# A change to a kernel

A Trainium2 kernel in raw Bass. Each change is traced through the code before it is run; then its result is given, and at the end why.

## The inputs

From the reference program:

~~~python
kernel_name = 'mk_conv_seq_d2_conv_nhwc384_r4_8acd6d'
~~~

The reference program's inputs, by name, type and shape:

~~~text
x: float32 [16, 16, 16, 96]
L0_conv_n1_g: float32 [96]
L0_conv_n1_b: float32 [96]
L0_conv_w_in: float32 [96, 192]
L0_conv_b_in: float32 [192]
L0_conv_k_conv: float32 [3, 3, 1, 192]
L0_conv_on_g: float32 [192]
L0_conv_on_b: float32 [192]
L0_conv_w_out: float32 [192, 96]
L0_conv_b_out: float32 [96]
L0_conv_n2_g: float32 [96]
L0_conv_n2_b: float32 [96]
L0_conv_w1: float32 [96, 384]
L0_conv_b1: float32 [384]
L0_conv_w2: float32 [384, 96]
L0_conv_b2: float32 [96]
L1_conv_norm1_scale: float32 [96]
L1_conv_norm1_bias: float32 [96]
L1_conv_Wu: float32 [96, 96]
L1_conv_bu: float32 [96]
L1_conv_Wg: float32 [96, 96]
L1_conv_bg: float32 [96]
L1_conv_A: float32 [96, 96]
L1_conv_norm2_scale: float32 [96]
L1_conv_norm2_bias: float32 [96]
L1_conv_mlp_w1: float32 [96, 384]
L1_conv_mlp_b1: float32 [384]
L1_conv_mlp_w2: float32 [384, 96]
L1_conv_mlp_b2: float32 [96]
~~~

## The kernel

This version passes the check below. Parts that the changes do not touch are left out, as marked.

~~~python
from contextlib import ExitStack
import concourse.bass as bass
from concourse import mybir
F32 = mybir.dt.float32
F32R = mybir.dt.float32r
ALU = mybir.AluOpType
ACT = mybir.ActivationFunctionType
IMAGES, SIDE, D = 16, 16, 96
INNER, HIDDEN, STEPS = 2 * D, 4 * D, 8
DECAY, GAIN = 0.6, 0.4
P = 128
TOKENS = SIDE * SIDE
TILES = IMAGES // 2
TILE = 2 * TOKENS
CHUNKS = TILE // P
HB = INNER - P
HJ = HIDDEN // P
ROW = SIDE + 1
IMG = ROW * ROW
LEAD = ROW + 1
TAPS = [(dy, dx) for dy in (-1, 0, 1) for dx in (-1, 0, 1)]
EPS0, EPS1 = 1e-5, 1e-6
COLS = (["n1_g", "n1_b", "b_inA", "b_inB"] + [f"kA{t}" for t in range(9)] + [f"kB{t}" for t in range(9)]
# ... lines 24 to 28 left out
def tile_known(t):
    return not isinstance(t, int) or 0 <= t < TILES
def is_last(t):
    return isinstance(t, int) and t == TILES - 1
def wait(engine, sem, count):
    if not isinstance(count, int) or count > 0:
        engine.wait_ge(sem, count)
def build(nc, x, cols_d, rows_d, w0_d, w1_d, mix_d, ident_d, out):
    x_d = x.rearrange("(t i p) f -> t p i f", i=2, p=P)
    out_d = out.rearrange("(t i p) f -> t p i f", i=2, p=P)
    with ExitStack() as ctx:
        def sb(name, cols, dt=F32, rows=P):
            return ctx.enter_context(nc.sbuf_tensor(name, [rows, cols], dt))
        def sem(name):
            return ctx.enter_context(nc.semaphore(name))
        bank = [ctx.enter_context(nc.psum_tensor(f"bank{b}", [P, 512], F32)) for b in range(8)]
# ... lines 45 to 60 left out
        B = {n: bias[:, k:k + 1] for k, n in enumerate(
            ["inA", "inB", "b1_0", "b1_1", "b1_2", "m1_0", "m1_1", "m1_2", "u", "u_neg_half", "g_half", "v_half"])}
        def col(name, n=P):
            k = COLS.index(name)
            return cols[0:n, k:k + 1]
# ... lines 66 to 71 left out
        power, minus, eps0, eps1 = (sb(n, 4) for n in ("power", "minus", "eps0", "eps1"))
        xn1, xn2, xn3, xn4 = (sb(f"xn{k}", CHUNKS * D) for k in (1, 2, 3, 4))
        xc1, xc2, xc3, xc4 = (sb(f"xc{k}", TILE) for k in (1, 2, 3, 4))
        xh1, xh2, xh3, xh4 = (sb(f"xh{k}", TILE, F32R) for k in (1, 2, 3, 4))
        xl1, xl2, xl3, xl4 = (sb(f"xl{k}", TILE, F32R) for k in (1, 2, 3, 4))
        SPAN_A, SPAN_B = LEAD + 2 * IMG + LEAD, LEAD + IMG + LEAD
        pA, pB = sb("pA", SPAN_A), sb("pB", SPAN_B)
# ... lines 79 to 87 left out
        s = {n: sem(n) for n in (
# ... lines 89 to 93 left out
            "hid_psum", "gelu_done", "w2_done", "x3_ready",
            "bn3_step", "mv3_ready", "ln3_step", "xn3_ready", "tr3_done", "x3_split", "x3_lo", "ugv_psum",
            "ugv_ready", "bits_set", "seeded", "step_done", "q_ready", "h8_ready", "trh_done", "x4_ready",
            "bn4_step", "mv4_ready", "ln4_step", "xn4_ready", "x4b_ready", "tr4_done", "x4_split", "x4_lo",
            "hid1_psum", "gelu1_done", "m2_done", "y_ready", "y_stored")}
        block = ctx.enter_context(nc.Block())
        def x_tile(t):
            return x_all[:, bass.ts(t, CHUNKS * D)]
        def half(h):
            return slice(h * TOKENS, (h + 1) * TOKENS)
        def rec(k, h):
            return bank[REC_BANK[2 * h + k % 2]][0:D, 0:TOKENS]
# ... lines 106 to 119 left out
        def tap_views(k):
            dy, dx = TAPS[k]
            at = LEAD + dy * ROW + dx
            shifted = (pA[:, at:at + (2 * SIDE + 1) * ROW], pB[:, at:at + SIDE * ROW])
            return [(acc[:, :].rearrange("c (r w) -> c r w", w=SIDE),
                     src.rearrange("c (r w) -> c r w", w=ROW)[:, :, 0:SIDE])
                    for acc, src in zip((cA, cB), shifted)]
# ... lines 127 to 131 left out
            def load_x(t):
                sp.wait_ge(s["x_loaded"], 16 * t)
                sp.dma_start(x_tile(t).rearrange("p (i f) -> p i f", i=2), x_d[t]).then_inc(s["x_loaded"], 16)
# ... lines 135 to 147 left out
        def _(pool):
# ... lines 149 to 154 left out
            def split_low(lo, v, hi):
                return pool.tensor_tensor(lo[0:D, :], v[0:D, :], hi[0:D, :].bitcast(F32), ALU.subtract)
            def inverse_std(rs, mv, eps, step, done):
                pool.tensor_tensor(rs[:, :], mv[:, 1:8:2], eps[:, :], ALU.add).then_inc(step, 1)
                pool.wait_ge(step, done + 1)
                pool.tensor_tensor(rs[:, :], rs[:, :], power[:, :], ALU.pow).then_inc(step, 1)
            def minus_mean(ng, mv, step):
                pool.tensor_tensor(ng[:, :], mv[:, 0:8:2], minus[:, :], ALU.mult).then_inc(step, 1)
            def normalize(xn, v, ng, rs, ready):
                for k in range(CHUNKS):
                    pool.tensor_scalar(xn[:, k * D:(k + 1) * D], v[:, k * D:(k + 1) * D], ng[:, k:k + 1],
                                       rs[:, k:k + 1], ALU.add, ALU.mult).then_inc(ready, 1)
            def add_row(res, v, row, ready):
                pool.tensor_tensor(res.rearrange("p (k c) -> p k c", c=D),
                                   v.rearrange("p (k c) -> p k c", c=D),
                                   row.unsqueeze(1).broadcast_to([P, CHUNKS, D]), ALU.add).then_inc(ready, 1)
            def body0(i):
# ... lines 172 to 197 left out
                if tile_known(c):
                    pool.wait_ge(s["x_loaded"], 16 * c + 16)
                    if isinstance(i, int) and i == 0:
                        pool.wait_ge(s["prep"], PREP_BROW)
                    wait(pool, s["x2_ready"], 4 * c)
# ... lines 203 to 205 left out
            def ln3_std(n):
                if tile_known(n):
                    pool.wait_ge(s["mv3_ready"], 4 * n + 4)
                    wait(pool, s["xn3_ready"], 4 * n)
                    inverse_std(rs3, mv3, eps1, s["ln3_step"], 2 * n)
            def ln3_low(f):
                if tile_known(f):
                    pool.wait_ge(s["x3_split"], 2 * f + 2)
                    wait(pool, s["ugv_psum"], 3 * f)
                    split_low(xl3, xc3, xh3).then_inc(s["x3_lo"], 1)
            def head(i):
                if i == TILES - 2:
                    ln3_std(0)
                if i == TILES - 1:
                    ln3_low(0)
                if i == TILES:
                    ln3_std(1)
            def body1(i):
                n, f, m = i + 2, i + 1, i - 1
                if tile_known(m):
                    pool.wait_ge(s["mv4_ready"], 4 * m + 4)
                    wait(pool, s["xn4_ready"], 4 * m)
                    inverse_std(rs4, mv4, eps1, s["ln4_step"], 2 * m)
                ln3_std(n)
                ln3_low(f)
                if tile_known(m):
                    wait(pool, s["y_ready"], m)
                    add_row(x4b[:, :], x4[:, :], rows[:, 2 * D:3 * D], s["x4b_ready"])
                if tile_known(m) and not is_last(m):
                    pool.wait_ge(s["x4_split"], 2 * m + 2)
                    wait(pool, s["hid1_psum"], 3 * m)
                    split_low(xl4, xc4, xh4).then_inc(s["x4_lo"], 1)
            run(pool, body0, body1, head)
        @block.scalar
        def _(act):
# ... lines 241 to 243 left out
            def split_high(xc, xh, src, done):
                act.activation(xc, src, ACT.Copy).then_inc(done, 1)
                act.activation(xh, src, ACT.Copy).then_inc(done, 1)
            def gelu0(g, banks):
                wait(act, s["w2_done"], g)
                for j in range(HJ):
                    act.wait_ge(s["hid_psum"], 3 * g + j + 1)
                    act.activation(hid[:, j * TILE:(j + 1) * TILE], bank[banks[j]][:, :], ACT.Gelu,
                                   bias=B[f"b1_{j}"]).then_inc(s["gelu_done"], 1)
            def split3(f):
                if tile_known(f):
                    act.wait_ge(s["tr3_done"], f + 1)
                    wait(act, s["x3_lo"], f)
                    wait(act, s["ugv_psum"], 3 * f)
                    split_high(xc3[0:D, :], xh3[0:D, :], bank[T_BANK][0:D, :], s["x3_split"])
            def normalize1(n):
                if not tile_known(n):
                    return
                act.wait_ge(s["ln1_step"], 4 * n + 4)
                act.wait_ge(s["x_loaded"], 16 * n + 16)
                wait(act, s["trx_done"], n)
                xt = x_tile(n)
                for k in range(CHUNKS):
                    act.activation(xn1[:, k * D:(k + 1) * D], xt[:, k * D:(k + 1) * D], ACT.Identity,
                                   bias=ng1[:, k:k + 1], scale=rs1[:, k:k + 1]).then_inc(s["xn1_ready"], 1)
            def padded_images(f):
                if not tile_known(f):
                    return
                act.wait_ge(s["p_psum"], 2 * f + 2)
                if isinstance(f, int) and f == 0:
                    act.wait_ge(s["pads_zero"], 4)
                    act.wait_ge(s["prep"], PREP_BIAS0)
# ... lines 276 to 287 left out
            def body0(i):
                n, f, m, g = i + 2, i + 1, i - 1, i - 2
                if tile_known(m):
                    for k in range(2):
# ... lines 292 to 294 left out
                        act.activation(local[:, k * 384:(k + 1) * 384], bank[4 + k][:, 0:384],
                                       ACT.Copy).then_inc(s["local_ready"], 1)
                if isinstance(i, int) and i == TILES:
                    split3(0)
                if tile_known(f):
# ... lines 300 to 317 left out
                if tile_known(m):
# ... lines 319 to 321 left out
                    act.activation(mcB[:, :], bank[5][:, 0:TOKENS], ACT.Copy).then_inc(s["mc_ready"], 1)
                first_w_in = isinstance(i, int) and i == -1
                if first_w_in:
                    padded_images(f)
                else:
                    normalize1(n)
                if tile_known(g) and not is_last(g):
                    gelu0(g, (6, 7, 6))
                if not first_w_in:
                    padded_images(f)
                else:
                    normalize1(n)
            def body1(i):
                f, c, m, g = i + 1, i, i - 1, i - 2
                def seed(k):
                    if tile_known(c):
                        if isinstance(i, int) and i == 0 and k < 2:
                            act.wait_ge(s["bits_set"], 2 * k + 2)
                        for h in range(2):
                            if k != 1:
                                wait(act, s["q_ready"], QS * c + (2 * k - 2 + h if k else h - 1))
                            act.activation(rec(k, h), vh[0:D, half(h)], ACT.Copy).then_inc(s["seeded"], 1)
                def gelu(j):
                    if tile_known(g):
                        if j == 0:
                            wait(act, s["m2_done"], g)
                        act.wait_ge(s["hid1_psum"], 3 * g + j + 1)
                        act.activation(hid1[:, j * TILE:(j + 1) * TILE], bank[M1_BANK[j]][:, :],
                                       ACT.Gelu_apprx_tanh, bias=B[f"m1_{j}"]).then_inc(s["gelu1_done"], 1)
                if tile_known(c):
                    act.wait_ge(s["ugv_psum"], 3 * c + 1)
                    wait(act, s["seeded"], 14 * c)
                    act.activation(vh[0:D, :], bank[V_BANK][0:D, :], ACT.Identity,
                                   bias=B["v_half"][0:D]).then_inc(s["ugv_ready"], 1)
                    act.wait_ge(s["ugv_psum"], 3 * c + 2)
                    wait(act, s["q_ready"], QS * c)
                    act.activation(th[0:D, :], bank[G_BANK][0:D, :], ACT.Tanh, bias=B["g_half"][0:D],
                                   scale=0.5).then_inc(s["ugv_ready"], 1)
                    act.wait_ge(s["ugv_ready"], 3 * c + 1)
                seed(0)
                if tile_known(c):
                    act.wait_ge(s["ugv_psum"], 3 * c + 3)
                    wait(act, s["h8_ready"], c)
                    act.activation(nu[0:D, :], bank[U_BANK][0:D, :], ACT.Identity, bias=B["u_neg_half"][0:D],
                                   scale=-0.5).then_inc(s["ugv_ready"], 1)
                seed(1)
                if isinstance(i, int) and i == 0:
                    seed(2)
                    gelu0(TILES - 1, M1_BANK)
                    act.preload_act_table(ACT.Gelu_apprx_tanh)
                else:
                    gelu(0)
                    gelu(1)
                    seed(2)
                    gelu(2)
                seed(3)
                split3(f)
                seed(4)
                seed(5)
                if tile_known(m):
                    act.wait_ge(s["tr4_done"], m + 1)
                    wait(act, s["x4_lo"], m)
                    wait(act, s["hid1_psum"], 3 * m)
                    split_high(xc4[0:D, :], xh4[0:D, :], bank[T_BANK][0:D, :], s["x4_split"])
                seed(6)
            act.preload_act_table(ACT.Gelu)
            run(act, body0, body1)
        @block.vector
        def _(dve):
            def stats(st, mv, chunk, step, ready, t, between):
                for k in range(CHUNKS):
                    dve.bn_stats(st[:, 6 * k:6 * k + 6], chunk(k)).then_inc(step, 1)
                between(0)
                dve.wait_ge(step, 4 * t + 4)
                between(1)
                for k in range(CHUNKS):
                    dve.bn_aggr(mv[:, 2 * k:2 * k + 2], st[:, 6 * k:6 * k + 6]).then_inc(ready, 1)
            count = [0]
            def prep(instruction):
                count[0] += 1
                instruction.then_inc(s["prep"], 1)
                return count[0]
            def prep_now():
                return count[0]
            def split_weight(v, hi, lo, width, done):
                dve.wait_ge(s["prep"], done)
                high = prep(dve.tensor_copy(hi[0:D, 0:width], v[0:D, 0:width]))
                dve.wait_ge(s["prep"], high)
                return prep(dve.tensor_tensor(lo[0:D, 0:width], v[0:D, 0:width],
                                              hi[0:D, 0:width].bitcast(F32), ALU.subtract))
            def w0s(name, n=P):
                return w0[0:n, W0[name][0]:W0[name][1]]
            def w1s(name, n=P):
                return w1[0:n, W1[name][0]:W1[name][1]]
            def scaled(res, v, factor, scale2=None):
                return prep(dve.tensor_scalar(res, v, factor, scale2, ALU.mult, ALU.bypass if scale2 is None else ALU.mult))
            def setup_w_in():
                dve.wait_ge(s["cols_loaded"], 16)
                dve.wait_ge(s["w0_loaded"], 16)
                done = scaled(wi_f[0:D, :], w0s("w_in", D), col("n1_g", D))
                done = split_weight(wi_f, wi_h, wi_l, 384, done)
                assert done == PREP_WIN
# ... lines 424 to 441 left out
                for res, v, lo, hi in ((woA, woA_f, 0, P), (woB0, woB_f, 0, HB), (woB1, woB_f, HB, P)):
                    done = prep(dve.scalar_tensor_tensor(out=res[lo:hi, :], in0=bank[6][lo:hi, 0:D],
                                                         scalar=-1.0 / INNER, in1=v[lo:hi, :],
                                                         op0=ALU.mult, op1=ALU.add))
                assert done == PREP_WOC
                done = scaled(w1_f[0:D, :], w0s("w1", D), col("n2_g", D))
                done = split_weight(w1_f, w1_h, w1_l, 384, done)
                assert done == PREP_W1
            def setup1():
                dve.wait_ge(s["w1_loaded"], 16)
                prep(dve.tensor_tensor(a_i[0:D, :], w1s("A", D), ident[0:D, 0:D], ALU.subtract))
                done = scaled(a_half[0:D, :], w1s("A", D), 0.5)
                dve.wait_ge(s["prep_psum"], 4)
                done = prep(dve.tensor_copy(wuT[0:D, :], bank[7][0:D, 0:D]))
                assert done == PREP_WUT
                dve.wait_ge(s["prep_psum"], 5)
                bu = prep(dve.tensor_tensor(B["u"][0:D], bank[6][0:D, 0:1], col("bu", D), ALU.add))
                assert bu == PREP_BU
                prep(dve.tensor_tensor(B["g_half"][0:D], bank[6][0:D, 1:2], col("bg", D), ALU.add))
                for j in range(HJ):
                    prep(dve.tensor_tensor(B[f"m1_{j}"], bank[6][:, 2 + j:3 + j], col(f"m1_{j}"), ALU.add))
                assert prep_now() == PREP_BG + HJ
            def setup2():
                dve.wait_ge(s["prep"], PREP_BG)
                scaled(B["u_neg_half"][0:D], B["u"][0:D], -0.5)
                scaled(B["g_half"][0:D], B["g_half"][0:D], 0.5)
                scaled(w3_f[0:D, 0:2 * D], w1[0:D, 0:2 * D], col("s3", D))
                dve.wait_ge(s["prep_psum"], 6)
                done = scaled(w3_f[0:D, 2 * D:3 * D], bank[7][0:D, P:P + D], col("s3", D), 0.5)
                split_weight(w3_f, w3_h, w3_l, 3 * D, done)
                scaled(B["v_half"][0:D], bank[7][0:D, 2 * P:2 * P + 1], 0.5)
                done = scaled(m1_f[0:D, :], w1s("m1", D), col("s4", D))
                done = split_weight(m1_f, m1_h, m1_l, 384, done)
                assert done == PREP_ALL
            def residual3(e, psum):
                dve.wait_ge(s["x2b_ready"], e + 1)
                dve.wait_ge(s["w2_done"], e + 1)
                dve.tensor_tensor(x_tile(e), psum[:, 0:384], x_tile(e), ALU.add).then_inc(s["x3_ready"], 1)
            def normalize(xn, v, mv, rs, ready):
                for k in range(CHUNKS):
                    dve.tensor_scalar(xn[:, k * D:(k + 1) * D], v[:, k * D:(k + 1) * D],
                                      mv[:, 2 * k:2 * k + 1], rs[:, k:k + 1],
                                      ALU.subtract, ALU.mult).then_inc(ready, 1)
            def ln3_stats(n, between=lambda h: None):
                dve.wait_ge(s["x3_ready"], n + 1)
                wait(dve, s["ln3_step"], 2 * n)
                wait(dve, s["xn3_ready"], 4 * n)
                xt = x_tile(n)
                stats(st3, mv3, lambda k: xt[:, k * D:(k + 1) * D], s["bn3_step"], s["mv3_ready"], n, between)
            def ln3_normalize(n):
                if tile_known(n):
                    dve.wait_ge(s["ln3_step"], 2 * n + 2)
                    wait(dve, s["tr3_done"], n)
                    normalize(xn3, x_tile(n), mv3, rs3, s["xn3_ready"])
            def head(i):
                if i == TILES - 2:
                    ln3_stats(0)
                if i == TILES - 1:
                    ln3_normalize(0)
                    ln3_stats(1)
                if i == TILES:
                    ln3_normalize(1)
            def body0(i):
                n, c, m, e = i + 2, i, i - 1, i - 3
                def tap(k, groups=(0, 1)):
                    if not tile_known(c):
                        return
                    for grp in groups:
                        acc, src = tap_views(k)[grp]
                        if k == 1:
                            dve.wait_ge(s["tap0_done"], 2 * c + 1 + grp)
                        else:
                            dve.wait_ge(s["conv_step"], 16 * c + 2 * k - 3 + grp)
                        dve.scalar_tensor_tensor(out=acc, in0=src, scalar=col(f"k{'AB'[grp]}{k}"), in1=acc,
                                                 op0=ALU.mult, op1=ALU.add).then_inc(s["conv_step"], 1)
                if isinstance(i, int) and i == -1:
                    setup_w_in()
                if isinstance(i, int) and i == 2:
                    setup2()
                if tile_known(n):
                    dve.wait_ge(s["x_loaded"], 16 * n + 16)
                    wait(dve, s["ln1_step"], 4 * n)
                    xt = x_tile(n)
                    stats(st1, mv1, lambda k: xt[:, k * D:(k + 1) * D], s["bn1_step"], s["mv1_ready"], n,
                          between=lambda grp: tap(1, [grp]))
                else:
                    tap(1)
                if isinstance(i, int) and i == -1:
                    setup0()
                tap(2)
                tap(3)
                if tile_known(e):
                    residual3(e, bank[7])
                if isinstance(i, int) and i == 1:
                    setup1()
                early = 6 if isinstance(i, int) and i == 1 else 4
                for k in range(4, early + 1):
                    tap(k)
                if tile_known(m):
                    dve.wait_ge(s["mixed_ready"], 2 * m + 2)
                    wait(dve, s["lnm_step"], 2 * m)
                    stats(stm, mvm, lambda k: mixed[:, (k % 2) * 384 + (k // 2) * INNER:(k % 2) * 384 + (k // 2 + 1) * INNER],
                          s["bnm_step"], s["mvm_ready"], m, between=lambda grp: tap(early + 1, [grp]))
                else:
                    tap(early + 1)
                for k in range(early + 2, 8):
                    tap(k)
                if tile_known(m):
                    dve.wait_ge(s["xb_ready"], m + 1)
                    dve.wait_ge(s["lnm_step"], 2 * m + 2)
                    wait(dve, s["xn2_ready"], 4 * m)
                    wait(dve, s["x2b_ready"], m)
                    dve.wait_ge(s["wout_done"], m + 1)
                    for k in range(CHUNKS):
                        dve.scalar_tensor_tensor(out=x2[:, k * D:(k + 1) * D], in0=bank[1][:, k * D:(k + 1) * D],
                                                 scalar=rsm[:, k:k + 1], in1=xb[:, k * D:(k + 1) * D],
                                                 op0=ALU.mult, op1=ALU.add).then_inc(s["x2_ready"], 1)
                    wait(dve, s["ln2_step"], 3 * m)
                    dve.wait_ge(s["x2_ready"], 4 * m + 4)
                    stats(st2, mv2, lambda k: x2[:, k * D:(k + 1) * D], s["bn2_step"], s["mv2_ready"], m,
                          between=lambda grp: tap(8, [grp]))
                else:
                    tap(8)
            def body1(i):
                n, c, m, g = i + 2, i, i - 1, i - 2
                def step(k, halves=(0, 1)):
                    if tile_known(c):
                        for h in halves:
                            dve.wait_ge(s["step_done"], 14 * c + 2 * k + h + 1)
                            dve.scalar_tensor_tensor(out=q[0:D, half(h)], in0=th[0:D, half(h)], scalar=1.0,
                                                     in1=rec(k, h), op0=ALU.add, op1=ALU.mult)\
                               .then_inc(s["q_ready"], 1)
                if tile_known(c):
                    dve.wait_ge(s["ugv_ready"], 3 * c + 3)
                    dve.scalar_tensor_tensor(out=q[0:D, :], in0=th[0:D, :], scalar=1.0, in1=nu[0:D, :],
                                             op0=ALU.add, op1=ALU.mult).then_inc(s["q_ready"], 1)
                if tile_known(m):
                    dve.wait_ge(s["trh_done"], m + 1)
                    wait(dve, s["xn4_ready"], 4 * m)
                    wait(dve, s["x4b_ready"], m)
                    dve.tensor_tensor(x4[:, :], bank[T_BANK][:, 0:384], x_tile(m), ALU.add).then_inc(s["x4_ready"], 1)
                    wait(dve, s["ln4_step"], 2 * m)
                    dve.wait_ge(s["x4_ready"], m + 1)
                    stats(st4, mv4, lambda k: x4[:, k * D:(k + 1) * D], s["bn4_step"], s["mv4_ready"], m,
                          between=lambda h: step(0, [h]))
                else:
                    step(0)
                step(1)
                if tile_known(n):
                    ln3_stats(n, between=lambda h: step(2, [h]))
                else:
                    step(2)
                step(3)
                if tile_known(m):
                    dve.wait_ge(s["ln4_step"], 2 * m + 2)
                    wait(dve, s["tr4_done"], m)
                    normalize(xn4, x4, mv4, rs4, s["xn4_ready"])
                step(4)
                if tile_known(g):
                    dve.wait_ge(s["x4b_ready"], g + 1)
                    wait(dve, s["y_stored"], 16 * g)
                    dve.wait_ge(s["m2_done"], g + 1)
                    dve.tensor_tensor(y[:, :], bank[V_BANK][:, 0:384], x4b[:, :], ALU.add).then_inc(s["y_ready"], 1)
                if isinstance(i, int) and i == 0:
                    residual3(TILES - 1, bank[V_BANK])
                step(5)
                ln3_normalize(n)
                step(6)
                if is_last(m):
                    dve.wait_ge(s["x4_split"], 2 * m + 2)
                    dve.wait_ge(s["hid1_psum"], 3 * m)
                    dve.tensor_tensor(xl4[0:D, :], xc4[0:D, :], xh4[0:D, :].bitcast(F32), ALU.subtract)\
                       .then_inc(s["x4_lo"], 1)
                if tile_known(c):
                    wait(dve, s["trh_done"], c)
                    dve.wait_ge(s["q_ready"], QS * c + QS)
                    dve.scalar_tensor_tensor(out=h8[0:D, :], in0=nu[0:D, :], scalar=-2.0, in1=q[0:D, :],
                                             op0=ALU.mult, op1=ALU.add).then_inc(s["h8_ready"], 1)
            run(dve, body0, body1, head)
        @block.tensor
        def _(pe):
            def wc0(name, lo=0, hi=None, n=P):
                a, b = W0[name]
                return w0[0:n, a + lo:b if hi is None else a + hi]
            def wc1(name, lo=0, hi=None, n=P):
                a, b = W1[name]
                return w1[0:n, a + lo:b if hi is None else a + hi]
            def setup_bias():
                pe.wait_ge(s["cols_loaded"], 16)
                pe.wait_ge(s["w0_loaded"], 16)
                pe.matmul(bank[4][:, 0:1], wc0("w_in", 0, 128, D), col("n1_b", D), start=True, stop=True)
                pe.matmul(bank[4][:, 1:2], wc0("w_in", 128, 256, D), col("n1_b", D), start=True, stop=False)
                pe.matmul(bank[4][:, 1:2], wc0("w_in", 256, 384, D), col("n1_b", D), start=False, stop=True)
                pe.wait_ge(s["w0_loaded2"], 16)
                for j in range(HJ):
                    last = pe.matmul(bank[4][:, 2 + j:3 + j], wc0("w1", j * P, (j + 1) * P, D), col("n2_b", D),
                                     start=True, stop=True)
                last.then_inc(s["prep_psum"], 1)
            def setup_w_out():
                pe.wait_ge(s["prep"], PREP_WOUT)
                pe.matmul(bank[5][:, 0:D], onbA[:, :], wc0("w_outA"), start=True, stop=False)
                pe.matmul(bank[5][:, 0:D], onbB[0:HB, :], wc0("w_outB", n=HB), start=False, stop=True)\
                  .then_inc(s["prep_psum"], 1)
                pe.matmul(bank[6][:, 0:D], ones[:, :], woA_f[:, :], start=True, stop=False)
                pe.matmul(bank[6][:, 0:D], ones[0:HB, :], woB_f[0:HB, :], start=False, stop=True)\
                  .then_inc(s["prep_psum"], 1)
            def setup1():
                pe.wait_ge(s["w1_loaded"], 16)
                pe.transpose(bank[7][0:D, 0:D], wc1("Wu", n=D), ident[0:D, 0:D]).then_inc(s["prep_psum"], 1)
                pe.matmul(bank[6][0:D, 0:1], wc1("Wu", n=D), col("c3", D), start=True, stop=True)
                pe.matmul(bank[6][0:D, 1:2], wc1("Wg", n=D), col("c3", D), start=True, stop=True)
                for j in range(HJ):
                    last = pe.matmul(bank[6][:, 2 + j:3 + j], wc1("m1", j * P, (j + 1) * P, D), col("c4", D),
                                     start=True, stop=True)
                last.then_inc(s["prep_psum"], 1)
            def setup2():
                pe.wait_ge(s["prep"], PREP_BU)
                pe.matmul(bank[7][0:D, P:P + D], wuT[0:D, :], a_i[0:D, :], start=True, stop=True)
                pe.matmul(bank[7][0:D, 2 * P:2 * P + 1], a_i[0:D, :], B["u"][0:D], start=True, stop=True)\
                  .then_inc(s["prep_psum"], 1)
            def transposes(dst, src, done):
                for k in range(CHUNKS):
                    last = pe.transpose(dst[0:D, k * P:(k + 1) * P], src[:, k * D:(k + 1) * D], ident[:, :])
                last.then_inc(done, 1)
            def three_passes(dst, wh, wl, xh, xl, first=True, last=True):
                pe.matmul(dst, wh, xh, start=first, stop=False)
                pe.matmul(dst, wh, xl, start=False, stop=False)
                return pe.matmul(dst, wl, xh, start=False, stop=last)
            def mlp1(g, j, psum):
                if j == 0:
                    pe.wait_ge(s["x2_lo"], g + 1)
                    pe.wait_ge(s["x2_split"], 2 * g + 2)
                    wait(pe, s["gelu_done"], 3 * g)
                w = slice(P * j, P * (j + 1))
                three_passes(psum[:, :], w1_h[0:D, w], w1_l[0:D, w], xh2[0:D, :], xl2[0:D, :])\
                    .then_inc(s["hid_psum"], 1)
            def mlp2(e, j, psum):
                pe.wait_ge(s["gelu_done"], 3 * e + max(j + 1, 2))
                for k in range(CHUNKS):
                    last = pe.matmul(psum[:, k * D:(k + 1) * D],
                                     hid[:, j * TILE + k * P:j * TILE + (k + 1) * P],
                                     wc0("w2", j * D, (j + 1) * D), start=(j == 0 and k == 0),
                                     stop=(j == HJ - 1), skip_group_check=True)
                if j == HJ - 1:
                    last.then_inc(s["w2_done"], 1)
            def ln3_transposes(f):
                pe.wait_ge(s["xn3_ready"], 4 * f + 4)
                wait(pe, s["x4_ready"], f - 1)
                transposes(bank[T_BANK], xn3, s["tr3_done"])
            def ugv(f, k):
                if k == 0:
                    pe.wait_ge(s["x3_lo"], f + 1)
                    pe.wait_ge(s["x3_split"], 2 * f + 2)
                    if isinstance(f, int) and f == 0:
                        pe.wait_ge(s["p_ready"], 2 * TILES)
                        pe.wait_ge(s["gelu_done"], 3 * TILES - 3)
                    elif isinstance(f, int) and f == 1:
                        pe.wait_ge(s["x3_ready"], TILES)
                    else:
                        wait(pe, s["y_ready"], f - 2)
                w = slice((2, 1, 0)[k] * D, ((2, 1, 0)[k] + 1) * D)
                three_passes(bank[(V_BANK, G_BANK, U_BANK)[k]][0:D, :], w3_h[0:D, w], w3_l[0:D, w],
                             xh3[0:D, :], xl3[0:D, :]).then_inc(s["ugv_psum"], 1)
            def body0(i):
                f, m, g, e = i + 1, i - 1, i - 2, i - 3
                if isinstance(i, int) and i == 1:
                    pe.wait_ge(s["prep"], PREP_WOC)
                if tile_known(e):
                    mlp2(e, 0, bank[7])
                if tile_known(m):
                    wait(pe, s["mc_ready"], 2 * m)
                    for grp, parts in enumerate((((0, cA, 0), (2, cA, 2 * P + SIDE)), ((1, cB, 0),))):
# ... lines 714 to 716 left out
                                last = pe.transpose(bank[4 + k][:, part * P:(part + 1) * P],
                                                    acc[:, at + k * P:at + (k + 1) * P], ident[:, :])
                        last.then_inc(s["cT_done"], 1)
                if isinstance(i, int) and i == -1:
                    setup_bias()
                if tile_known(f):
                    pe.wait_ge(s["xn1_ready"], 4 * f + 4)
                    wait(pe, s["x1_split"], 2 * f)
                    if isinstance(i, int) and i == -1:
                        pe.wait_ge(s["ident_loaded"], 16)
                    transposes(bank[0], xn1, s["trx_done"])
                if isinstance(i, int) and i == -1:
                    setup_w_out()
                if isinstance(i, int) and i == 1:
                    setup1()
                if tile_known(e):
                    mlp2(e, 1, bank[7])
                    mlp2(e, 2, bank[7])
                if isinstance(i, int) and i == TILES:
                    ln3_transposes(0)
                if isinstance(i, int) and i == TILES + 1:
                    for k in range(3):
                        ugv(0, k)
                if tile_known(m):
                    pe.wait_ge(s["local_ready"], 2 * m + 2)
                    if isinstance(i, int) and i == 1:
                        pe.wait_ge(s["mix_loaded"], 16)
                    for a in range(2):
                        for k in range(2):
                            last = pe.matmul(bank[4 + a][:, 0:384],
                                             mix[:, k * TOKENS + a * P:k * TOKENS + (a + 1) * P],
                                             local[:, k * 384:(k + 1) * 384], start=(k == 0), stop=(k == 1))
                        last.then_inc(s["mix_done"], 1)
                if isinstance(i, int) and i == 1:
                    setup2()
                if tile_known(g):
                    pe.wait_ge(s["xn2_ready"], 4 * g + 4)
                    pe.wait_ge(s["x2_ready"], 4 * g + 4)
                    transposes(bank[1], xn2, s["tr2_done"])
                if tile_known(m):
                    pe.wait_ge(s["mixed_ready"], 2 * m + 2)
                    for im in range(2):
                        for a in range(2):
                            src = mixed[:, a * 384 + 2 * P * im:a * 384 + 2 * P * im + P]
                            k = 2 * im + a
                            pe.transpose(bank[4][:, k * P:(k + 1) * P], src, ident[:, :])
                    for a in range(2):
                        last = pe.transpose(bank[5][:, a * P:(a + 1) * P], mixed[:, a * 384 + P:a * 384 + 2 * P],
                                            ident[:, :])
                    last.then_inc(s["mtr_done"], 1)
                if tile_known(f):
                    pe.wait_ge(s["x1_lo"], f + 1)
                    pe.wait_ge(s["x1_split"], 2 * f + 2)
                    if isinstance(i, int) and i == -1:
                        pe.wait_ge(s["prep"], PREP_WIN)
                    wait(pe, s["p_ready"], 2 * f)
                    three_passes(bank[2][:, :], wi_h[0:D, 0:P], wi_l[0:D, 0:P], xh1[0:D, :], xl1[0:D, :])\
                        .then_inc(s["p_psum"], 1)
                    for im in range(2):
                        w = slice(P * (im + 1), P * (im + 2))
                        x_ = slice(TOKENS * im, TOKENS * (im + 1))
                        last = three_passes(bank[3][:, 0:TOKENS], wi_h[0:D, w], wi_l[0:D, w], xh1[0:D, x_],
                                            xl1[0:D, x_], first=(im == 0), last=(im == 1))
                    last.then_inc(s["p_psum"], 1)
                if tile_known(m):
                    pe.wait_ge(s["mc_ready"], 2 * m + 2)
                    wait(pe, s["x2_split"], 2 * m)
                    for k in range(CHUNKS):
                        im, a = k // 2, k % 2
                        pe.matmul(bank[1][:, k * D:(k + 1) * D], mcA[:, k * P:(k + 1) * P], woA[:, :],
                                  start=True, stop=False)
                        last = pe.matmul(bank[1][:, k * D:(k + 1) * D], mcB[:, a * P:(a + 1) * P],
                                         (woB0, woB1)[im][:, :], start=False, stop=True)
                    last.then_inc(s["wout_done"], 1)
                if tile_known(g) and not is_last(g):
                    if isinstance(i, int) and i == 2:
                        pe.wait_ge(s["prep"], PREP_ALL)
                    mlp1(g, 0, bank[6])
                    wait(pe, s["x3_ready"], g)
                    mlp1(g, 1, bank[7])
                    pe.wait_ge(s["gelu_done"], 3 * g + 1)
                    mlp1(g, 2, bank[6])
            def head(i):
                if i != TILES + 1:
                    return
                for k in range(2):
                    for h in range(2):
                        if k == 0:
                            pe.wait_ge(s["mc_ready"], 2 * TILES)
                        elif h == 0:
                            pe.wait_ge(s["x3_ready"], TILES - 1)
                        else:
                            pe.wait_ge(s["x2_split"], 2 * TILES)
                        pe.matmul(rec(k, h), a_half[0:D, :], xc1[0:D, half(h)], start=True, stop=True)\
                          .then_inc(s["bits_set"], 1)
            def body1(i):
                f, c, m, g = i + 1, i, i - 1, i - 2
                def step(k):
                    if tile_known(c):
                        for h in range(2):
                            pe.wait_ge(s["seeded"], 14 * c + 2 * k + h + 1)
                            pe.wait_ge(s["q_ready"], QS * c + max(2 * k + h, 1))
                            pe.matmul(rec(k, h), a_half[0:D, :], q[0:D, half(h)], start=False, stop=True,
                                      skip_group_check=True).then_inc(s["step_done"], 1)
                def m1(j):
                    if isinstance(i, int) and i == 0:
                        pe.wait_ge(s["ugv_ready"], j + 1)
                        mlp1(TILES - 1, j, bank[M1_BANK[j]])
                    if tile_known(g):
                        if j == 0:
                            pe.wait_ge(s["x4_lo"], g + 1)
                            pe.wait_ge(s["x4_split"], 2 * g + 2)
                        if tile_known(c):
                            pe.wait_ge(s["ugv_ready"], 3 * c + j + 1)
                        elif j == 0:
                            pe.wait_ge(s["y_ready"], g)
                        w = slice(P * j, P * (j + 1))
                        three_passes(bank[M1_BANK[j]][:, :], m1_h[0:D, w], m1_l[0:D, w], xh4[0:D, :], xl4[0:D, :])\
                            .then_inc(s["hid1_psum"], 1)
                def m2(j):
                    if isinstance(i, int) and i == 0:
                        mlp2(TILES - 1, j, bank[V_BANK])
                    if tile_known(g):
                        pe.wait_ge(s["gelu1_done"], 3 * g + j + 1)
                        for k in range(CHUNKS):
                            last = pe.matmul(bank[V_BANK][:, k * D:(k + 1) * D],
                                             hid1[:, j * TILE + k * P:j * TILE + (k + 1) * P],
                                             wc1("m2", j * D, (j + 1) * D), start=(j == 0 and k == 0),
                                             stop=(j == HJ - 1), skip_group_check=True)
                        if j == HJ - 1:
                            last.then_inc(s["m2_done"], 1)
                if tile_known(m):
                    pe.wait_ge(s["h8_ready"], m + 1)
                    wait(pe, s["x4_split"], 2 * m)
                    for k in range(CHUNKS):
                        last = pe.transpose(bank[T_BANK][:, k * D:(k + 1) * D], h8[0:D, k * P:(k + 1) * P],
                                            ident[0:D, 0:D])
                    last.then_inc(s["trh_done"], 1)
                m1(0)
                m1(1)
                step(0)
                m1(2)
                step(1)
                if tile_known(f):
                    ln3_transposes(f)
                m2(0)
                step(2)
                m2(1)
                step(3)
                m2(2)
                step(4)
                if tile_known(m):
                    pe.wait_ge(s["xn4_ready"], 4 * m + 4)
                    pe.wait_ge(s["x4_ready"], m + 1)
                    if tile_known(f):
                        pe.wait_ge(s["x3_split"], 2 * f + 2)
                    transposes(bank[T_BANK], xn4, s["tr4_done"])
                step(5)
                if tile_known(f):
                    ugv(f, 0)
                step(6)
                if tile_known(f):
                    ugv(f, 1)
                    ugv(f, 2)
            run(pe, body0, body1, head)
QS = 2 * STEPS - 1
T_BANK = 0
V_BANK, G_BANK, U_BANK = M1_BANK = 2, 3, 6
REC_BANK = (4, 7, 5, 1)
PREP_WIN = 3
PREP_WOUT = 7
PREP_BIAS0 = 12
PREP_BROW = 13
PREP_WOC = 16
PREP_W1 = 19
PREP_WUT = 22
PREP_BU = 23
PREP_BG = 24
PREP_ALL = 37
VECTORS = {
    "n1_g": "L0_conv_n1_g", "n1_b": "L0_conv_n1_b", "n2_g": "L0_conv_n2_g", "n2_b": "L0_conv_n2_b",
    "s3": "L1_conv_norm1_scale", "c3": "L1_conv_norm1_bias", "bu": "L1_conv_bu", "bg": "L1_conv_bg",
    "s4": "L1_conv_norm2_scale", "c4": "L1_conv_norm2_bias"}
def kernel(**inputs):
    import numpy as np
    import concourse.bacc as bacc
    from concourse.bass_utils import run_bass_kernel_spmd
    a = {k: np.asarray(v) for k, v in inputs.items()}
    cols = np.zeros((P, len(COLS)), np.float32)
    def put(name, v):
        cols[:len(v), COLS.index(name)] = v
    def put_inner(name, v):
        k = {"k": lambda g: name.replace("?", g)}["k"]
        put(k("A"), v[:P])
        put(k("B"), np.concatenate([v[P:], v[P:]]))
    for name, source in VECTORS.items():
        put(name, a[source])
    put_inner("b_in?", a["L0_conv_b_in"])
    put_inner("on_g?", a["L0_conv_on_g"])
    put_inner("on_b?", a["L0_conv_on_b"])
    taps = a["L0_conv_k_conv"].reshape(9, INNER)
    for t in range(9):
        put_inner(f"k?{t}", taps[t])
    for j in range(HJ):
        put(f"b1_{j}", a["L0_conv_b1"][j * P:(j + 1) * P])
        put(f"m1_{j}", a["L1_conv_mlp_b1"][j * P:(j + 1) * P])
    rows = np.concatenate([a["L0_conv_b_out"], a["L0_conv_b2"], a["L1_conv_mlp_b2"]])[None, :]
    w0 = np.zeros((P, 1248), np.float32)
    w0[:D, 0:P] = a["L0_conv_w_in"][:, :P]
    w0[:D, P:P + HB] = a["L0_conv_w_in"][:, P:]
    w0[:D, 2 * P + HB:3 * P] = a["L0_conv_w_in"][:, P:]
    w0[:, 384:480] = a["L0_conv_w_out"][:P]
    w0[:, 480:576] = np.concatenate([a["L0_conv_w_out"][P:]] * 2)
    w0[:D, 576:960] = a["L0_conv_w1"]
    w0[:, 960:1248] = a["L0_conv_w2"].reshape(HJ, P, D).transpose(1, 0, 2).reshape(P, HJ * D)
    w1 = np.zeros((P, 960), np.float32)
    w1[:D, 0:96] = a["L1_conv_Wu"]
    w1[:D, 96:192] = a["L1_conv_Wg"]
    w1[:D, 192:288] = a["L1_conv_A"]
    w1[:D, 288:672] = a["L1_conv_mlp_w1"]
    w1[:, 672:960] = a["L1_conv_mlp_w2"].reshape(HJ, P, D).transpose(1, 0, 2).reshape(P, HJ * D)
    at = np.arange(SIDE)
    both_ways = GAIN * DECAY ** np.abs(at[:, None] - at[None, :]) * (1 + (at[:, None] == at[None, :]))
    eye = np.eye(SIDE)
    mix = np.eye(TOKENS) + 0.25 * (np.kron(eye, both_ways) + np.kron(both_ways, eye))
    mix = mix.reshape(TOKENS, P, 2).transpose(0, 2, 1).reshape(TOKENS, TOKENS).astype(np.float32)
    arrays = {"x": np.ascontiguousarray(a["x"].reshape(IMAGES * P, 2 * D)), "cols": cols, "rows": rows, "w0": w0,
              "w1": w1, "mix": mix, "ident": np.eye(P, dtype=np.float32)}
    nc = bacc.Bacc("TRN2", target_bir_lowering=False, num_devices=1)
    args = [nc.dram_tensor(f"in_{n}", v.shape, F32, kind="ExternalInput").ap() for n, v in arrays.items()]
    out = nc.dram_tensor("out", (IMAGES * P, 2 * D), F32, kind="ExternalOutput").ap()
    build(nc, *args, out)
    r = run_bass_kernel_spmd(nc, [{f"in_{n}": v for n, v in arrays.items()}], core_ids=[0])
    return r.results[0]["out"].reshape(IMAGES, SIDE, SIDE, D)
~~~

## The check

Each version is built for the chip and then run in the instruction-level simulator with its race detector on. The run must end, and the outputs must be finite and agree with the reference within bounds. A version can fail by a data race, a semaphore race, a deadlock, NaN or inf, wrong values, a read of memory that it has not written, or a refusal by the build. The simulator fills memory that was never written with NaN and refuses most reads of bytes that still belong to an earlier tile.

## Change 1, to the kernel above

~~~diff
--- before.py
+++ after.py
@@ -534,7 +534,7 @@
                     residual3(e, bank[7])
                 if isinstance(i, int) and i == 1:
                     setup1()
-                early = 6 if isinstance(i, int) and i == 1 else 4
+                early = 4 if isinstance(i, int) and i == 1 else 4
                 for k in range(4, early + 1):
                     tap(k)
                 if tile_known(m):
@@ -597,6 +597,11 @@
                     wait(dve, s["tr4_done"], m)
                     normalize(xn4, x4, mv4, rs4, s["xn4_ready"])
                 step(4)
+                if is_last(m):
+                    dve.wait_ge(s["x4_split"], 2 * m + 2)
+                    dve.wait_ge(s["hid1_psum"], 3 * m)
+                    dve.tensor_tensor(xl4[0:D, :], xc4[0:D, :], xh4[0:D, :].bitcast(F32), ALU.subtract)\
+                       .then_inc(s["x4_lo"], 1)
                 if tile_known(g):
                     dve.wait_ge(s["x4b_ready"], g + 1)
                     wait(dve, s["y_stored"], 16 * g)
@@ -607,11 +612,6 @@
                 step(5)
                 ln3_normalize(n)
                 step(6)
-                if is_last(m):
-                    dve.wait_ge(s["x4_split"], 2 * m + 2)
-                    dve.wait_ge(s["hid1_psum"], 3 * m)
-                    dve.tensor_tensor(xl4[0:D, :], xc4[0:D, :], xh4[0:D, :].bitcast(F32), ALU.subtract)\
-                       .then_inc(s["x4_lo"], 1)
                 if tile_known(c):
                     wait(dve, s["trh_done"], c)
                     dve.wait_ge(s["q_ready"], QS * c + QS)
@@ -809,6 +809,12 @@
                             pe.wait_ge(s["x2_split"], 2 * TILES)
                         pe.matmul(rec(k, h), a_half[0:D, :], xc1[0:D, half(h)], start=True, stop=True)\
                           .then_inc(s["bits_set"], 1)
+            def ln4_transposes(m):
+                pe.wait_ge(s["xn4_ready"], 4 * m + 4)
+                pe.wait_ge(s["x4_ready"], m + 1)
+                if tile_known(m + 2):
+                    pe.wait_ge(s["x3_split"], 2 * (m + 2) + 2)
+                transposes(bank[T_BANK], xn4, s["tr4_done"])
             def body1(i):
                 f, c, m, g = i + 1, i, i - 1, i - 2
                 def step(k):
@@ -859,18 +865,16 @@
                 step(1)
                 if tile_known(f):
                     ln3_transposes(f)
+                if is_last(m):
+                    ln4_transposes(m)
                 m2(0)
                 step(2)
                 m2(1)
                 step(3)
                 m2(2)
                 step(4)
-                if tile_known(m):
-                    pe.wait_ge(s["xn4_ready"], 4 * m + 4)
-                    pe.wait_ge(s["x4_ready"], m + 1)
-                    if tile_known(f):
-                        pe.wait_ge(s["x3_split"], 2 * f + 2)
-                    transposes(bank[T_BANK], xn4, s["tr4_done"])
+                if tile_known(m) and not is_last(m):
+                    ln4_transposes(m)
                 step(5)
                 if tile_known(f):
                     ugv(f, 0)
~~~

### Trace

1. The hunks, in order.
   - DVE `body0`: `early` becomes 4 at i = 1 as well (was 6). Touches the place of taps 5, 6 and 7 on cA/cB, relative to the `mixed` statistics (stm, mvm, `conv_step`, `bnm_step`).
   - DVE `body1`: the `is_last(m)` subtraction into xl4 is added after `step(4)`, ahead of the y add. Touches xl4, xc4, xh4, `x4_split`, `hid1_psum`, `x4_lo`.
   - DVE `body1`: the same block is removed after `step(6)`.
   - PE: new helper `ln4_transposes(m)`. Touches bank 0, xn4, `xn4_ready`, `x4_ready`, `x3_split`, `tr4_done`.
   - PE `body1`: it is called before `m2(0)` for the last m. The old block after `step(4)` is kept for other m through the helper.

2. `early` at i = 1 (c = 1, m = 0). Taps 2, 3, setup1, tap 4, then `dve.wait_ge(s["mixed_ready"], 2)`, then the stats with tap 5 inside, then 6 and 7, then tap 8 around the x2 stats. Every tap from 1 to 8 is still issued once. The count waits are 16·1 + 2k − 3 + grp. Tap 5 group 0 waits 23; tap 4 group 0 brought the count to 16 + 7 = 23. Tap 5 group 1 waits 24, which tap 4 group 1 gives. Tap 6 group 0 waits 25, given by tap 5 group 0. The chain holds.

3. Does the earlier wait for `mixed_ready` at i = 1 close a cycle with setup? PE at i = 1 waits `PREP_WOC`, then transposes, runs `setup1`, and mixes tile 0 after `local_ready` 2. Only after the mix does it wait `PREP_BU` in `setup2`. DVE finishes its setup1 before it waits for `mixed_ready`, so `PREP_BU` is already supplied. DVE setup1 itself needs `prep_psum` 4 and 5, which PE raises before the mix. The printed producers for tile 0's mix need cA/cB of tile 0, whose DVE taps all ran at i = 0. The ACT lines that copy `mixed` (partly left out: body0) serve every i with the same code, and i = 2 to 7 already run with `early` 4. ACT's `padded_images(f)`, the likely user of tap progress for c, is issued at the end of its body, after the mixed copies. No printed line makes `mixed_ready` 2 wait on taps 5 or 6 of tile 1.

4. Are the stats at i = 1 exposed to a memory hazard by the shift? They read `mixed` behind `mixed_ready` 2 and write stm and mvm, behind `wait(dve, s["lnm_step"], 0)`, the first use. Taps touch cA, cB, pA, pB only. `between(0)` puts tap 5 group 0 before the wait on the step count, and `bn_aggr` comes after that wait. Disjoint bytes, nothing new unordered.

5. The moved xl4 block runs at m = 7, so i = 8: c = 8 and n = 10 are unknown, g = 6. `step(...)` and `ln3_normalize(10)` do nothing. DVE order: x4 add, stats, normalize xn4 (`xn4_ready` 32), then waits `x4_split` 16 and `hid1_psum` 21, subtraction (`x4_lo` 8), then the y add for g = 6 (waits `x4b_ready` 7, `y_stored` 96, `m2_done` 7).

6. Can the wait for `x4_split` 16 deadlock, now that y of tile 6 is behind it? ACT raises it after gelu(0..2) of g = 6, `tr4_done` 8, `x4_lo` 7 and `hid1_psum` 21.
   - gelu(0) waits `m2_done` 6, from PE at i = 7. The gelus need `hid1_psum` 19, 20, 21.
   - PE's m1(0) at i = 8 waits `x4_lo` 7, `x4_split` 14 and, as c is unknown, `y_ready` 6. That `y_ready` comes from DVE at i = 7 (g = 5). It is not the y add moved behind the block.
   - `tr4_done` 8 comes from the new PE position, after m1(2) and before m2(0). It needs only `xn4_ready` 32 and `x4_ready` 8, both earlier on DVE.
   With the old PE place, tr4 followed m2(2), which needs the gelus only; neither place needs y of tile 6. No cycle.

7. Can PE stall forever at the new transposes? `xn4_ready` 32 needs DVE's `ln4_step` 16. Pool at i = 8 starts with `mv4_ready` 32 and `xn4_ready` 28, then `inverse_std`, adding steps 15 and 16. Pool reaches that after i = 7, whose `add_row` waits `y_ready` 6 and whose `split_low` waits `x4_split` 14 and `hid1_psum` 18, all from iteration 7. DVE's x4 add waits `trh_done` 8, which PE raised at the head of its i = 8, and `x4b_ready` 7, from Pool at i = 7. Pool's later `add_row` for m = 7 waits `y_ready` 7, produced by the y add; nothing in steps 5 to 7 waits for `x4b_ready` 8. It drains.

8. Bank 0 at the new place. Earlier writer: the h8 transposes on PE, read by DVE's x4 add, covered by `x4_ready` 8. ACT's split3 reader of bank 0: f = 9 is unknown, and tile 7's split3 ran at i = 6; at i = 7 ACT's split of tile 6 read bank 0, covered by PE's `wait(pe, s["x4_split"], 14)` at i = 8. After tr4, ACT reads bank 0 while m2 writes bank 2: different banks. The next PE write to bank 0 would need m = 8, absent.

9. m2(0) after the transposes writes bank 2 with `start` at j = 0, k = 0. Its wait `gelu1_done` 19 shows that ACT has read bank 2. Each transpose writes bank 0, so it clears no bits of bank 2's group.

10. xl4, xc4, xh4 bytes. Readers of the old xl4 are m1 of tile 6: `hid1_psum` 21 closes that write after read. The DVE reads of xc4 and xh4 follow `x4_split` 16. ACT's overwrite of them followed `x4_lo` 7, i.e. Pool's read for tile 6. Two engines raise `x4_lo`, but the eighth increment follows the seventh through ACT's wait. At i = 9 PE's m1(0) for g = 7 waits `x4_lo` 8, `x4_split` 16, and `y_ready` 7, which covers bank 2's read by the y add.

11. Other m: `tile_known(m + 2)` equals `tile_known(f)` since m + 2 = i + 1, and `2 * (m + 2) + 2` equals the old count. With a loop index both conditions are true and `is_last` is False, so exactly one call is traced. At i = 8 the first call runs and the second does not; at i = 9, m = 8 is unknown and neither runs. `run` is left out, but existing DVE and Pool uses of `is_last` already rely on a Python integer at i = 8. `ln4_transposes` is defined before `body1` and after `transposes`. Operands are unchanged.

12. Weighing: no fault was followed to an end. The riskiest new access is PE's early write to bank 0 at i = 8, closed by `pe.wait_ge(s["x4_ready"], m + 1)` and the earlier `x4_split` 14 wait. The riskiest new wait is DVE's `x4_split` 16 before y of tile 6, closed because tr4 does not need y of tile 6 and m1 needs only `y_ready` 6. The forecast is a pass, with the unprinted ACT lines as the residual risk.

Verdict before the run: it passes the check (chance of passing: 93 in 100).

### Result

The version passed the check.

## Why change 1 passed

A near version deadlocked:

~~~text
DeadlockException: Deadlock detected!
simulate(): machine quiescent with 17 timeline(s) still parked — deadlock:
  The program has branches, so an instruction said to be still to come may never run.
  Core 0: PE is stuck at I-3374 (Matmult, kernel.py:664): x3_split (Sem152) is 16 and must be >= 18. Everything found on this core that adds to it has run; ACT I-1077 (Activation, kernel.py:246) is the last in program order.
  Core 0: SP is stuck at I-3473 (FusedRegOps, just before kernel.py:144): y_ready (Sem174) is 6 and must be >= 7. DVE I-2249 (TensorTensor, kernel.py:609)
~~~

From that version to this one:

~~~diff
--- before.py
+++ after.py
@@ -535,5 +535,5 @@
                 if isinstance(i, int) and i == 1:
                     setup1()
-                early = 6 if isinstance(i, int) and i == 1 else 4
+                early = 4 if isinstance(i, int) and i == 1 else 4
                 for k in range(4, early + 1):
                     tap(k)
@@ -813,6 +813,6 @@
                 pe.wait_ge(s["xn4_ready"], 4 * m + 4)
                 pe.wait_ge(s["x4_ready"], m + 1)
-                if not is_last(m):
-                    pe.wait_ge(s["x3_split"], 2 * m + 6)
+                if tile_known(m + 2):
+                    pe.wait_ge(s["x3_split"], 2 * (m + 2) + 2)
                 transposes(bank[T_BANK], xn4, s["tr4_done"])
             def body1(i):
~~~

The easiest break is the wait on `x3_split` inside `ln4_transposes(m)`. It keeps the transposes into bank 0 behind ACT's read of the next tile there, but the final tile's split raises `x3_split` only to 2·8 = 16. At m = 6 (i = 7) the tile m + 2 = 8 does not exist. `if tile_known(m + 2):` is then false, so PE skips the wait. At m = 5 it waits for 2·7 + 2 = 16, which is reached.

The near version guarded with `if not is_last(m):` and waited for `2 * m + 6`. At m = 6 that guard is true and the count is 18. The message shows this: PE stuck on a Matmult with `x3_split` at 16 and needing 18, and every increment found has already run. SP waiting for `y_ready` 7 likely follows, because PE never reaches its next iteration.

The last tile's early transposes at i = 8 hold as well. They wait for `xn4_ready` 32 and `x4_ready` 8. The second covers bank 0's previous reader, DVE's x4 add; ACT's read before that is covered by `wait(pe, s["x4_split"], 2 * m)`, count 14. The DVE subtraction waits for `x4_split` 16, which depends on those transposes and not on the y add placed after it. The rules come from the code; the message confirms the first.

On a chip. No chip run of this version is shown, and a pass in the simulator leaves that open.

The trace in hindsight. The forecast was right. Step 11 decided it: "`tile_known(m + 2)` equals `tile_known(f)`", with the same count as before. It did not run m = 6, the one tile where that guard differs from `not is_last(m)`. Steps 6 to 8 close the moved transposes and the subtraction, and their counts 14, 16, 21 and 32 recount correctly.

Step 4 is false in "Taps touch cA, cB, pA, pB only": each tap also reads `cols` through `col(...)`. That read changes no conclusion.

Step 3 rested partly on left-out ACT lines and on a guess, "the likely user of tap progress". The pass settles in the simulator that taps 5 and 6 may come later at i = 1, and that `run` gives `is_last` an integer at i = 8.

To carry over. When a wait moves into a helper shared by several tiles, evaluate its guard and its count for the second-to-last tile as well as the last. Compare that count with the total its producer can ever reach.
